# A change to a kernel

A Trainium2 kernel in raw Bass. Each change is traced through the code before it is run; then its result is given, and at the end why.

## The inputs

From the reference program:

~~~python
kernel_name = 'mk_pixart_seq_d4_seqx_r4_d05e4d'
~~~

The reference program's inputs, by name, type and shape:

~~~text
x: float32 [2, 1024, 256]
ctx_1024: float32 [2, 64, 256]
cond_1024: float32 [2, 256]
L0_xcond_Wq: float32 [256, 256]
L0_xcond_bq: float32 [256]
L0_xcond_Wkv: float32 [256, 512]
L0_xcond_bkv: float32 [512]
L0_xcond_Wp: float32 [256, 256]
L0_xcond_bp: float32 [256]
L0_xcond_Wss_q: float32 [256, 512]
L0_xcond_bss_q: float32 [512]
L0_xcond_Wss_kv: float32 [256, 512]
L0_xcond_bss_kv: float32 [512]
L1_xcond_ln_gamma: float32 [256]
L1_xcond_ln_beta: float32 [256]
L1_xcond_Wq: float32 [256, 256]
L1_xcond_Wk: float32 [256, 256]
L1_xcond_Wv: float32 [256, 256]
L1_xcond_router_W: float32 [768, 3]
L1_xcond_router_b: float32 [3]
L1_xcond_e_w1: float32 [3, 768, 512]
L1_xcond_e_b1: float32 [3, 512]
L1_xcond_e_w2: float32 [3, 512, 256]
L1_xcond_e_b2: float32 [3, 256]
L1_xcond_gate_w1: float32 [768, 256]
L1_xcond_gate_b1: float32 [256]
L1_xcond_gate_w2: float32 [256, 256]
L1_xcond_gate_b2: float32 [256]
L1_xcond_out_w: float32 [256, 256]
L1_xcond_out_b: float32 [256]
L2_xcond_W_mod: float32 [256, 1536]
L2_xcond_b_mod: float32 [1536]
L2_xcond_W_qkv: float32 [256, 768]
L2_xcond_b_qkv: float32 [768]
L2_xcond_W_proj: float32 [256, 256]
L2_xcond_b_proj: float32 [256]
L2_xcond_W_qc: float32 [256, 256]
L2_xcond_b_qc: float32 [256]
L2_xcond_W_kvc: float32 [256, 512]
L2_xcond_b_kvc: float32 [512]
L2_xcond_W_cproj: float32 [256, 256]
L2_xcond_b_cproj: float32 [256]
L2_xcond_W_mlp1: float32 [256, 1024]
L2_xcond_b_mlp1: float32 [1024]
L2_xcond_W_mlp2: float32 [1024, 256]
L2_xcond_b_mlp2: float32 [256]
L3_xcond_w_ada: float32 [256, 2304]
L3_xcond_b_ada: float32 [2304]
L3_xcond_w_qkv: float32 [256, 768]
L3_xcond_b_qkv: float32 [768]
L3_xcond_w_so: float32 [256, 256]
L3_xcond_b_so: float32 [256]
L3_xcond_w_q: float32 [256, 256]
L3_xcond_b_q: float32 [256]
L3_xcond_w_kv: float32 [256, 512]
L3_xcond_b_kv: float32 [512]
L3_xcond_w_co: float32 [256, 256]
L3_xcond_b_co: float32 [256]
L3_xcond_w_m1: float32 [256, 2048]
L3_xcond_b_m1: float32 [2048]
L3_xcond_w_m2: float32 [1024, 256]
L3_xcond_b_m2: float32 [256]
~~~

## The kernel

This version passes the check below. Parts that the changes do not touch are left out, as marked.

~~~python
from contextlib import ExitStack
import numpy as np
import concourse.bass as bass
import concourse.mybir as mybir
F32 = mybir.dt.float32
F32R = mybir.dt.float32r
ALU = mybir.AluOpType
ACT = mybir.ActivationFunctionType
X = mybir.AxisListType.X
P = 128
D = 256
KC = D // P
B = 2
L = 1024
T = L // P
NB = 2
TB = T // NB
BLK = TB * P
H = 16
HD = D // H
HC = P // HD
S = 64
SHIFT = 64
E = 3
RH = 512
MC = E * RH // P
HID = 1024
NC_HID = HID // P
TOPK = 16
VS = HD + 1
QK_SCALE = float(HD) ** -0.5
# ... lines 32 to 41 left out
M_HB = 48
N_MC = 62
C_BQ0, C_BP0, C_BK0, C_GAMMA, C_BETA, C_GB2, C_OUTB = range(62, 76, 2)
C_BQ2, C_BK2, C_BQC, C_BKC, C_BCP, C_BM1 = 76, 78, 80, 82, 84, 86
# ... lines 46 to 52 stand in the diff
KA = 4 * HD
N_SPR = 12 * 16
N_MROW = 4 * 16
UNITS = H * T
# ... lines 57 to 62 stand in the diff
    u = n % (2 * T)
    if n < 4 or u == 4:
        return ()
    return {5: (n - 5,), 6: (n - 5,), 7: (n - 5, n - 4)}.get(u, (n - 4,))
def build(nc, out, g):
    es = ExitStack()
    with es:
        base = (nc.sbuf_base + 63) // 64 * 64
        top = [base]
        def at(name, shape, dt, offset):
            return nc.alloc_sbuf_tensor_at(name, shape, dt, offset=offset)
        def keep(name, shape, dt=F32):
            size = int(np.prod(shape[1:])) * 4
            o = top[0]
            top[0] = o + (size + 31) // 32 * 32
            return at(name, shape, dt, o)
        def region(size):
            o = top[0]
            top[0] += size
            return o
        def sem(name):
            return es.enter_context(nc.semaphore(name))
        ident = keep("ident", [P, P])
# ... lines 86 to 91 stand in the diff
        vb2 = keep("vb2", [P, D])
        vb3 = keep("vb3", [P, D])
        rb = keep("rb", [P, E])
        colT = keep("colT", [P, N_COL])
        mod2 = keep("mod2", [P, B, N_MC])
        kT2 = keep("kT2", [P, 3, KC, B, S])
# ... lines 98 to 100 left out
        vw2 = keep("vw2", [P, B, N_VW])
        rc2 = keep("rc2", [P, B, E])
        mod = keep("mod", [P, N_MC])
        v_ctx = keep("v_ctx", [P, 3, HC, 32])
        kw = keep("kw", [P, KC, S + E])
# ... lines 106 to 111 stand in the diff
        mv = keep("mv", [P, NB, TB, 2])
        ve = keep("ve", [P, NB, TB])
        rstd = keep("rstd", [P, NB, TB])
        mx = keep("mx", [P, 2, H])
        mm = keep("mm", [P, 2, 2, T])
        mhl = keep("mhl", [P, 2, 2, 2, T], F32R)
# ... lines 118 to 124 left out
        RC1 = region(34 * 1024)
        RC2 = region(24 * 1024)
        RF = region(48 * 1024)
        assert top[0] <= nc.sbuf_usable_end, (top[0], nc.sbuf_usable_end)
        K1 = 1024
        def weights(start, items):
            made, o = [], start
            for name, shape in items:
                made.append(at(name, shape, F32, o))
                o += (int(np.prod(shape[1:])) * 4 + 31) // 32 * 32
            return made, o
# ... lines 136 to 139 left out
        assert e0 <= RC1
        (wproj, wqc, wcp, wm1, wm2, wqkv3, wso, wq3, wco), e1 = weights(RC1, [
            ("wproj", [P, KC, D]), ("wqc", [P, KC, D]), ("wcp", [P, KC, D]), ("wm1", [P, KC, HID]),
            ("wm2", [P, NC_HID, D]), ("wqkv3", [P, KC, 3 * D]), ("wso", [P, KC, D]), ("wq3", [P, KC, D]),
            ("wco", [P, KC, D])])
        assert e1 <= RC2
# ... lines 146 to 159 stand in the diff
        s_xh = at("s_xh", [P, 3, D], F32, RC1 + K1)
        s_mrow = [s_mrow01[:, 0], s_mrow01[:, 1], s_mrow2, s_mrow01[:, 0]]
        xhat = at("xhat", [P, T, D], F32, RF)
        yT = at("yT", [P, NB, KC, BLK], F32, RF)
        qT = at("qT", [P, NB, KC, BLK], F32, RF + 8 * K1)
        oT = at("oT", [P, NB, KC, BLK], F32, RF + 8 * K1)
# ... lines 166 to 171 stand in the diff
        vx = at("vx", [P, HC, 64], F32, RF + 40 * K1)
        o_tok = at("o_tok", [P, 2, D], F32, RF + 42 * K1)
        wprobT = at("wprobT", [P, 2, HC, P], F32, RF + 32 * K1)
        wkblk = at("wkblk", [P, 2, HC, P], F32, RF + 40 * K1)
        vw = at("vw", [P, N_VW], F32R, RC2)
        p1T = at("p1T", [P, NB, BLK], F32R, RC2 + 8 * K1)
# ... lines 178 to 203 left out
        ps = es.enter_context(nc.psum_tensor("ps", [P, 8, 512], F32))
        consts_ld, ident_ld, rows_ld, ctx_ld = sem("consts_ld"), sem("ident_ld"), sem("rows_ld"), sem("ctx_ld")
        s_mod_ld, s_kv_ld, s_l1_ld, rc1_ld = sem("s_mod_ld"), sem("s_kv_ld"), sem("s_l1_ld"), sem("rc1_ld")
        ra_ld, rc2_ld, out_stored = sem("ra_ld"), sem("rc2_ld"), [sem("out_stored0"), sem("out_stored1")]
        x_ld = [sem("x_ld0"), sem("x_ld1")]
        set_pe, set_act, set_dve, set_pool = sem("set_pe"), sem("set_act"), sem("set_dve"), sem("set_pool")
        mrow_done, mrow_copied = sem("mrow_done"), sem("mrow_copied")
        dve_step, ctx_var, ctx_rstd = sem("dve_step"), sem("ctx_var"), sem("ctx_rstd")
        begun = sem("begun")
# ... lines 213 to 223 stand in the diff
        lg_done, lg_sub, lg_exp, lg_ready, lg_turned, pT_made = (sem(n) for n in (
            "lg_done", "lg_sub", "lg_exp", "lg_ready", "lg_turned", "pT_made"))
        g1_done, g1_ready, g2_done, gT_ready, pbc_done, pbc_ready = (sem(n) for n in (
            "g1_done", "g1_ready", "g2_done", "gT_ready", "pbc_done", "pbc_ready"))
        ot_turned, passed = sem("ot_turned"), sem("passed")
        fill_ld, spread_ld, mrow_ld = sem("fill_ld"), [sem(f"spread_ld{i}") for i in range(4)], [sem("mrow_ld0"), sem("mrow_ld1")]
        h1_done, h1_act, h1_ready, w2_done, rT_ready = (sem(n) for n in (
            "h1_done", "h1_act", "h1_ready", "w2_done", "rT_ready"))
        h2_done, h2_ready, w22_done = sem("h2_done"), sem("h2_ready"), sem("w22_done")
        h3_done, h3_read, h3_ready, w32_done = sem("h3_done"), sem("h3_read"), sem("h3_ready"), sem("w32_done")
        v_done, v_ready, v2_clear = sem("v_done"), sem("v_ready"), sem("v2_clear")
        ring_ready, ring_read, hi_ready, lo_ready, full_done, full_ready = (sem(n) for n in (
            "ring_ready", "ring_read", "hi_ready", "lo_ready", "full_done", "full_ready"))
        st_ready, st_read, pv2_done, acc_read, mt_ready = (sem(n) for n in (
            "st_ready", "st_read", "pv2_done", "acc_read", "mt_ready"))
        w_hi, w_split, hs_lo, h2_lo = sem("w_hi"), sem("w_split"), sem("hs_lo"), sem("h2_lo")
        qk3_done, qk3_ready, v3_done, v3_ready, v3_clear = (sem(n) for n in (
            "qk3_done", "qk3_ready", "v3_done", "v3_ready", "v3_clear"))
        wk_ready, ws_ready, ws_read, wp_exp, wp_turned, wpT_ready, wpv_done, wo_ready = (sem(n) for n in (
            "wk_ready", "ws_ready", "ws_read", "wp_exp", "wp_turned", "wpT_ready", "wpv_done", "wo_ready"))
        block = es.enter_context(nc.Block())
        def rows(a):
# ... lines 246 to 252 left out
        def load_rows(eng, first, last):
            r = 0
            for i, name in enumerate(vectors):
# ... lines 256 to 263 left out
                if first <= i < last:
                    eng.dma_start(s_rows[r:r + n, :], a[0:n * P].rearrange("(n p) -> n p", p=P)).then_inc(rows_ld, 16)
# ... lines 266 to 268 left out
        def _(sp):
            sp.dma_start(s_ctx[:, :], g["ctx_1024"].rearrange("b s d -> (b s) d")).then_inc(ctx_ld, 16)
            sp.dma_start(ident[:, :], g["c_ident"]).then_inc(ident_ld, 16)
            load_rows(sp, 0, len(vectors))
            for tile, name in ((s_q1, "L1_xcond_Wq"), (s_k1, "L1_xcond_Wk"), (s_v1, "L1_xcond_Wv")):
                sp.dma_start(tile[:, :, :], rows(g[name])).then_inc(s_l1_ld, 16)
            for e in range(E):
                sp.dma_start(s_ev[:, e, :, :], rows(g["L1_xcond_e_w1"][e, D:2 * D, :])).then_inc(s_l1_ld, 16)
                sp.dma_start(s_an[:, e, :, :], rows(g["L1_xcond_e_w1"][e, 2 * D:3 * D, :])).then_inc(s_l1_ld, 16)
            for tile, name, part in ((s_gev, "L1_xcond_gate_w1", 1), (s_gan, "L1_xcond_gate_w1", 2),
                                     (s_rev, "L1_xcond_router_W", 1), (s_ran, "L1_xcond_router_W", 2)):
                sp.dma_start(tile[:, :, :], rows(g[name][part * D:(part + 1) * D, :])).then_inc(s_l1_ld, 16)
            sp.dma_start(head_mask[:, :], g["c_head_mask"]).then_inc(consts_ld, 16)
# ... lines 282 to 287 stand in the diff
            for i, name in enumerate(("L0_xcond_bkv", "L2_xcond_b_kvc", "L3_xcond_b_kv")):
                sp.dma_start(s_vb[:, i, :], g[name][D:2 * D].unsqueeze(0).broadcast_to([P, D])).then_inc(consts_ld, 16)
            sp.dma_start(b2[:, :], g["L1_xcond_e_b2"]).then_inc(consts_ld, 16)
            def load_ra():
                for tile, name in ((wq0, "L0_xcond_Wq"), (wp0, "L0_xcond_Wp"), (wg2, "L1_xcond_gate_w2"),
                                   (wout, "L1_xcond_out_w")):
                    sp.dma_start(tile[:, :, :], rows(g[name])).then_inc(ra_ld, 16)
                sp.dma_start(wqk2[:, :, :], rows(g["L2_xcond_W_qkv"][:, 0:2 * D])).then_inc(ra_ld, 16)
                sp.dma_start(wv2[:, :, :], rows(g["L2_xcond_W_qkv"][:, 2 * D:3 * D])).then_inc(ra_ld, 16)
                for e in range(E):
                    sp.dma_start(w1[:, e, :, :], rows(g["L1_xcond_e_w1"][e, 0:D, :])).then_inc(ra_ld, 16)
                sp.dma_start(wg1[:, :, :], rows(g["L1_xcond_gate_w1"][0:D, :])).then_inc(ra_ld, 16)
                sp.dma_start(kw[:, :, S:], rows(g["L1_xcond_router_W"][0:D, :])).then_inc(ra_ld, 16)
                sp.dma_start(w2[:, :, :], g["L1_xcond_e_w2"].rearrange("e (k p) n -> p (e k) n", p=P)).then_inc(ra_ld, 16)
            load_ra()
            def load_x0(b):
                sp.dma_start(x[:, 0:TB, :], g["x"][b, SHIFT:SHIFT + BLK, :].rearrange("(t p) d -> p t d", p=P)).then_inc(x_ld[0], 16)
            def sequence(b, more):
                xb = g["x"][b, :, :]
                sp.wait_ge(out_stored[1], b * 48 + 1)
                sp.dma_start(x[:, TB:T - 1, :], xb[SHIFT + BLK:L - SHIFT, :].rearrange("(t p) d -> p t d", p=P)).then_inc(x_ld[1], 16)
# ... lines 309 to 312 left out
                sp.dma_start(w3a[:, :, :], rows(g["L3_xcond_w_m1"])).then_inc(rc2_ld, 16)
                sp.dma_start(w3b[:, :, :], rows(g["L3_xcond_w_m2"])).then_inc(rc2_ld, 16)
# ... lines 315 to 335 left out
        def _(pe):
            def linear(bank, w, m, src):
                for c in range(KC):
                    ins = pe.matmul(ps[:, bank, :], w[:, c, m * P:(m + 1) * P], src[:, c, :],
                                    start=c == 0, stop=c == KC - 1)
                return ins
# ... lines 342 to 432 left out
            with pe.Fori(0, B) as b:
                def ln(i, k, bank=None):
                    pe.wait_ge(xhat_ready, b * 2 * N_LN + 2 * i + k + 1)
                    turn_block(k, xhat, bank).then_inc(ln_turned, 1)
                def query(i, k, ln_i, w):
                    pe.wait_ge(hT_ready, b * (2 * N_LN + 2) + ln_i + k + 1)
                    linear(4 * k + 2, w, 0, hT[:, k])
                    linear(4 * k + 3, w, 1, hT[:, k]).then_inc(q_done, 1)
                def residual(i, k, turn, w=None, o_wait=None, src=oT, bank=None):
                    if not turn:
                        bank = 4 * k + 2 if bank is None else bank
                        pe.wait_ge(*o_wait)
                        linear(bank, w, 0, src[:, k])
                        linear(bank + 1, w, 1, src[:, k]).then_inc(y_done, 1)
                    else:
                        bank = 4 * k if bank is None else bank
                        pe.wait_ge(yT_ready, b * 2 * N_RES + 2 * i + k + 1)
                        for t in range(TB):
                            for c in range(KC):
                                ins = pe.transpose(ps[:, bank + t // 2, t % 2 * D + c * P:t % 2 * D + (c + 1) * P],
# ... lines 453 to 514 stand in the diff
                context_attention(0, 0, 0, wq0, 0, wp0)
                def evidence_scores(k):
                    pe.wait_ge(hT_ready, b * (2 * N_LN + 2) + 2 + k + 1)
                    for t in range(TB):
# ... lines 519 to 535 left out
                def add_evidence(k):
# ... lines 537 to 539 left out
                    for t in range(TB):
                        rows, cols = slice(t * P, (t + 1) * P), slice(MC * P + D, MC * P + D + E)
# ... lines 542 to 605 left out
                def values(k):
                    pe.wait_ge(hT_ready, b * (2 * N_LN + 2) + 4 + k + 1)
                    for t in range(TB):
                        for c in range(KC):
                            ins = pe.matmul(ps[:, 4 * k + 2 + t // 2, t % 2 * D:(t % 2 + 1) * D], hT[:, k, c, t * P:(t + 1) * P],
                                            wv2[:, c, :], start=c == 0, stop=c == KC - 1)
                    ins.then_inc(v_done, 1)
# ... lines 613 to 648 left out
                def turn_maxima(p):
                    bank = take_key()
                    pe.wait_ge(mt_ready, b * NP + p + 1)
                    pe.transpose(ps[0:4 * T, bank, 0:P], mhl[:, p % 2, :, :, :].rearrange("p e i t -> p (e i t)").bitcast(F32), ident[:, :]).then_inc(st_ready, 1)
                def key_scores(p, u, half):
                    kc, e = u // 2, u % 2
                    r = slice(64 * e, 64 * e + KA)
                    bank = take_key()
                    entry_of[2 * T * p + u] = keys[0]
                    pe.matmul(ps[:, bank, :], kx[r, p % 4, kc * P:(kc + 1) * P], qx[r, p % 4, half * 512:(half + 1) * 512],
                              start=True, stop=True).then_inc(st_ready, 1)
# ... lines 660 to 826 left out
                residual(5, 0, True)
                residual(5, 1, False, wso, (wo_ready, u0 + N_UNIT))
                t0 = b * T
                def top_scores(t):
# ... lines 831 to 837 stand in the diff
                        ins = pe.matmul(ps[:, c, :], qT[:, t // TB, c, t % TB * P:(t % TB + 1) * P],
                                        kblk[:, c, :, :].rearrange("p h s -> p (h s)"), start=True, stop=True)
                    ins.then_inc(ts_ready, 1)
                def top_turn(t):
                    pe.wait_ge(top_ready, t0 + t + 1)
                    if t == 0:
                        pe.wait_ge(qT_ready, b * 2 * N_Q + 6)
                    else:
                        pe.wait_ge(toT_ready, t0 + t)
                    for half in range(2):
                        if half and t:
                            pe.wait_ge(to_ready, t0 + t)
# ... lines 850 to 852 left out
                def top_values(t):
                    pe.wait_ge(tpT_ready, t0 * 2 + 2 * t + 2)
# ... lines 855 to 857 left out
                def top_turn_outputs(t):
                    pe.wait_ge(to_ready, t0 + t + 1)
# ... lines 860 to 939 left out
        def _(act):
# ... lines 941 to 952 left out
            for bb in range(B):
                for c in range(KC):
                    col = C_COND + bb * KC + c
# ... lines 956 to 980 left out
            for tile, name in ((wproj, "L2_xcond_W_proj"), (wqc, "L2_xcond_W_qc"), (wcp, "L2_xcond_W_cproj"),
                               (wm1, "L2_xcond_W_mlp1"), (wm2, "L2_xcond_W_mlp2"), (wqkv3, "L3_xcond_w_qkv"),
                               (wso, "L3_xcond_w_so"), (wq3, "L3_xcond_w_q"), (wco, "L3_xcond_w_co")):
                act.dma_start(tile[:, :, :], rows(g[name])).then_inc(rc1_ld, 16)
            with act.Fori(0, B) as b:
                act.wait_ge(begun, b + 1)
                def ln(i, k, cols, bank=None):
                    bank = 4 * k if bank is None else bank
                    act.wait_ge(ln_turned, b * 2 * N_LN + 2 * i + k + 1)
                    for c in range(KC):
                        if cols is None:
                            ins = act.activation(hT[:, k, c, :], ps[:, bank + c, :], ACT.Copy)
                        else:
                            table, scale, bias = cols
# ... lines 995 to 997 left out
                    ins.then_inc(hT_ready, 1)
                def query(i, k, col):
                    act.wait_ge(q_done, b * 2 * N_Q + 2 * i + k + 1)
                    for c in range(KC):
                        ins = affine(qT[:, k, c, :], ps[:, 4 * k + 2 + c, :], 1.0, colT[:, col + c:col + c + 1])
                    ins.then_inc(qT_ready, 1)
                def residual(k, bank, scale, bias):
                    for c in range(KC):
                        ins = affine(yT[:, k, c, :], ps[:, bank + c, :], 1.0 if scale is None else mod[:, scale + c:scale + c + 1],
# ... lines 1007 to 1042 stand in the diff
                    act.wait_ge(p1_sub, b * NB + k + 1)
                    act.activation(p1[:, k, :, 0, :], p1[:, k, :, 0, :], ACT.Exp, scale=L1_SCALE).then_inc(p1_exp, 1)
                def evidence_turned(k):
                    act.wait_ge(p1_turned, b * NB + k + 1)
                    act.activation(p1T[:, k, :], ps[:, 4 * k, :], ACT.Copy).then_inc(p1T_hi, 1)
# ... lines 1048 to 1052 left out
                for k in range(NB):
                    act.wait_ge(lg_sub, b * NB + k + 1)
                    act.activation(lg[:, k, :, :], lg[:, k, :, :], ACT.Exp).then_inc(lg_exp, 1)
# ... lines 1056 to 1060 left out
                for k in range(NB):
                    act.wait_ge(lg_turned, b * NB + k + 1)
                    act.activation(pT[:, k, :], ps[0:E, 4 * k + 3, :], ACT.Copy).then_inc(pT_made, 1)
# ... lines 1064 to 1114 left out
                def outputs(p):
                    act.wait_ge(pv2_done, b * T * NP + T * p + T)
                    if p >= 2:
                        act.wait_ge(ring_ready, u0 + turned[p - 2])
                    act.activation(accS[:, p % 2, :], ps[:, 7, :], ACT.Copy).then_inc(acc_read, 1)
# ... lines 1120 to 1122 left out
                for qk in range(2):
                    col = (C_BQ2, C_BK2)[qk] + 1
# ... lines 1125 to 1205 left out
                t0 = b * T
# ... lines 1207 to 1211 left out
                def exp(t):
                    act.wait_ge(top_sub, t0 + t + 1)
                    act.activation(prob3[:, t % 3, :], prob3[:, t % 3, :], ACT.Exp, scale=QK_SCALE).then_inc(top_exp, 1)
# ... lines 1215 to 1226 left out
                def hidden(n):
# ... lines 1228 to 1233 left out
                    col = C_BM13 + NC_HID + m
# ... lines 1235 to 1285 left out
        def _(dve):
            steps = [0]
            def link(ins):
                steps[0] += 1
                ins.then_inc(dve_step, 1)
                dve.wait_ge(dve_step, steps[0])
# ... lines 1292 to 1295 left out
            dve.tensor_scalar(s_st[:, 9:10], s_st[:, 7:8], EPS6, None, ALU.add).then_inc(ctx_var, 1)
            dve.wait_ge(ctx_rstd, 1)
            for v in range(2):
                dve.tensor_scalar(s_xh[:, v, :], s_ctx[:, :], s_st[:, 6:7], s_st[:, 10 + v:11 + v], ALU.subtract, ALU.mult)
# ... lines 1300 to 1308 stand in the diff
            def plus_biases(first, bank, lot, lots, chunks):
                n = lots * chunks
                rows = ps[:, bank, :].rearrange("p (q i s) -> p s i q", q=4, i=4)
                return dve.tensor_tensor(mod2[:, :, first:first + n].rearrange("p b (i q) -> p b i q", q=chunks),
                                         rows[:, 0:B, lot:lot + lots, 0:chunks],
# ... lines 1314 to 1361 left out
            with dve.Fori(0, B) as b:
                dve.sem_clear(dve_step)
                steps[0] = 0
                def statistics(i, k):
                    for t in range(TB):
                        ins = dve.bn_stats(st[:, k, t, :], x[:, TB * k + t, :])
                    link(ins)
                    for t in range(TB):
                        ins = dve.bn_aggr(mv[:, k, t, :], st[:, k, t, :])
                    link(ins)
                    dve.tensor_scalar(ve[:, k, :], mv[:, k, :, 1], EPS5 if i < 2 else EPS6, None, ALU.add).then_inc(ve_ready, 1)
                def normalise(i, k):
                    dve.wait_ge(rstd_ready, b * 2 * N_LN + 2 * i + k + 1)
# ... lines 1375 to 1377 left out
                def residual(i, k, bank=None):
                    bank = 4 * k if bank is None else bank
                    dve.wait_ge(y_turned, b * 2 * N_RES + 2 * i + k + 1)
                    return dve.tensor_tensor(x[:, TB * k:TB * (k + 1), :].rearrange("p t d -> p (t d)"),
                                             x[:, TB * k:TB * (k + 1), :].rearrange("p t d -> p (t d)"),
                                             ps[:, bank:bank + 2, :].rearrange("p a n -> p (a n)"), ALU.add)
                def residual_norm(i):
# ... lines 1385 to 1388 left out
                    statistics(i + 1, 1)
                    normalise(i + 1, 1)
                def build_keys(i):
                    for c in range(KC):
                        dve.tensor_tensor(kblk[:, c, :, :], kT[:, i, c, :].unsqueeze(1).broadcast_to([P, HC, S]),
# ... lines 1394 to 1399 stand in the diff
                    r = rs[:, t % 2 * H:(t % 2 + 1) * H].rearrange("p (j a) -> p j a", a=2)
                    link(dve.reciprocal(r, o[:, :, 2 * HD:2 * HD + 2]))
                    if t >= 2:
                        dve.wait_ge(turned, u0 + t - 1)
# ... lines 1404 to 1431 stand in the diff
                dve.wait_ge(set_act, 4)
                dve.tensor_copy(mod[:, :], mod2[:, b, :])
                dve.tensor_copy(v_ctx[:, :, :, :], v_ctx2[:, b, :, :, :])
                dve.tensor_copy(kT[:, :, :, :], kT2[:, :, :, b, :])
                dve.tensor_copy(kw[:, :, 0:S], kw2[:, :, b, :])
                dve.tensor_copy(rc[:, :], rc2[:, b, :]).then_inc(begun, 1)
                dve.wait_ge(begun, b + 1)
# ... lines 1439 to 1445 stand in the diff
                statistics(1, 1)
                def evidence(k):
                    return ps[:, 4 * k + 3, 0:TB * (S + E)].rearrange("p (t n) -> p t n", n=S + E)
                def evidence_centre(k):
# ... lines 1450 to 1452 left out
                    dve.tensor_tensor(p1[:, k, :, 0, :], sc, r1m[:, k, :].unsqueeze(2).broadcast_to([P, TB, S]), ALU.subtract).then_inc(p1_sub, 1)
# ... lines 1454 to 1460 left out
                def evidence_lo(k):
                    dve.wait_ge(p1T_hi, b * NB + k + 1)
                    dve.tensor_tensor(p1lo[:, k, :], ps[0:S, 4 * k, :], p1T[0:S, k, :].bitcast(F32), ALU.subtract).then_inc(p1T_ready, 1)
# ... lines 1464 to 1519 left out
                def low_parts(qk):
                    dve.wait_ge(hi_ready, b * 2 * KC + qk + 1)
                    col = (C_BQ2, C_BK2)[qk]
                    dve.scalar_tensor_tensor(dense[2 * qk + 1][:, :], place(), colT[:, col:col + 1], dense[2 * qk][:, :].bitcast(F32),
                                             ALU.add, ALU.subtract).then_inc(ring_read, 1)
                def query_maximum(p, u):
                    e, t = 1 - u % 2, u // 2
                    return dve.tensor_reduce(mm[:, p % 2, e, t:t + 1], place(), X, ALU.max).then_inc(ring_read, 1)
                def maxima(p):
                    dve.wait_ge(ring_read, u0 + uses[0])
                    link(dve.tensor_copy(mhl[:, p % 2, :, 0, :], mm[:, p % 2, :, :]))
                    dve.tensor_tensor(mhl[:, p % 2, :, 1, :], mm[:, p % 2, :, :], mhl[:, p % 2, :, 0, :].bitcast(F32), ALU.subtract).then_inc(mt_ready, 1)
# ... lines 1532 to 1542 left out
                for n in range(-LEAD, UNITS):
                    (p, u), m = divmod(n, 2 * T), n + LEAD
                    q, at_m = divmod(m, 2 * T)
                    if m < UNITS:
                        query_maximum(q, at_m)
                        if at_m == 2 * T - 1:
                            maxima(q)
                    if u == 13 and p >= 1:
# ... lines 1551 to 1557 stand in the diff
                def tokens_lo(k):
                    dve.wait_ge(hT_ready, b * (2 * N_LN + 2) + 10 + k + 1)
                    dve.tensor_tensor(hs[:, k, 1, :, :], hT[:, k, :, :], hs[:, k, 0, :, :].bitcast(F32), ALU.subtract).then_inc(hs_lo, 1)
                def hidden_lo(n):
                    dve.wait_ge(h2_ready, n0 + n + 1)
                    dve.tensor_tensor(gelus[1][:, n % 4, :], gelu[:, n % 4, :], gelus[0][:, n % 4, :].bitcast(F32), ALU.subtract).then_inc(h2_lo, 1)
# ... lines 1564 to 1622 left out
                t0 = b * T
# ... lines 1624 to 1655 left out
                def divide(t):
                    outputs(t, 3, t0, tpv_done, to_turned, to_ready)
# ... lines 1658 to 1720 left out
        def _(pool):
# ... lines 1722 to 1727 left out
            with pool.Fori(0, B) as b:
# ... lines 1729 to 1800 left out
                for u in range(N_UNIT):
# ... lines 1802 to 1806 left out
                    pool.tensor_tensor(wkblk[:, u % 2, :, :], kT3[:, t // TB, c, t % TB * P:(t % TB + 1) * P].unsqueeze(1).broadcast_to([P, HC, P]),
                                       head_mask[:, :].unsqueeze(2).broadcast_to([P, HC, P]), ALU.mult).then_inc(wk_ready, 1)
                ln(6)
                t0 = b * T
                def centre(t):
                    pool.wait_ge(top_marked, t0 + t + 1)
                    sc = prob3[:, t % 3, :].rearrange("p (h s) -> p h s", s=S)
                    pool.tensor_tensor(sc, sc, m8[:, t % 2, :, 0].unsqueeze(2).broadcast_to([P, H, S]), ALU.subtract).then_inc(top_sub, 1)
# ... lines 1815 to 1820 left out
def constants():
    row = np.arange(P)
    head_mask = (row[:, None] // HD == np.arange(HC)).astype(np.float32)
    ones_ctx = (row[:, None] // S == np.arange(64 - 2 * HD)).astype(np.float32)
    ones_win = np.zeros((P, 2, 2 * HD), np.float32)
    ones_win[:, 0, :HD] = 1
    ones_win[:, 1, HD:] = 1
    fill = np.zeros((2, HD, 4, L), np.float32)
# ... lines 1829 to 1835 stand in the diff
    from concourse.bass_utils import run_bass_kernel_spmd
    arrays = {n: np.ascontiguousarray(np.asarray(a)) for n, a in inputs.items()}
    arrays.update(constants())
    nc = bacc.Bacc("TRN2", target_bir_lowering=False, num_devices=1)
    handles = {n: nc.dram_tensor(f"in_{n}_dram", a.shape, mybir.dt.from_np(a.dtype), kind="ExternalInput") for n, a in arrays.items()}
# ... lines 1841 to 1846 left out
~~~

## The check

Each version is built for the chip and then run in the instruction-level simulator with its race detector on. The run must end, and the outputs must be finite and agree with the reference within bounds. A version can fail by a data race, a semaphore race, a deadlock, NaN or inf, wrong values, a read of memory that it has not written, or a refusal by the build. The simulator fills memory that was never written with NaN and refuses most reads of bytes that still belong to an earlier tile.

## Change 1, to the kernel above

~~~diff
--- before.py
+++ after.py
@@ -46,7 +46,7 @@
 C_BQ3, C_BK3, C_BQ3C, C_BK3C, C_BM13 = 94, 96, 98, 100, 102
 C_COND = 118
 N_COL = 122
-N_LN, N_Q, N_RES, N_CA = 8, 3, 8, 3
+N_LN, N_Q, N_RES = 8, 3, 8
 NP = H // 2
 N_RING = 2 + H * T + NP
 N_KEY = 4 * T * NP + NP
@@ -57,6 +57,7 @@
 LEAD = 22
 N_RA = 12 * 16
 N_UNIT = T * KC
+N_CU = NB * KC
 def key_entries(p):
     return 2 * max(0, 2 * T * (p + 1) + 2 - LEAD) + p + 1
 def bursts_of(n):
@@ -86,6 +87,10 @@
         head_mask = keep("head_mask", [P, HC])
         ones_ctx = keep("ones_ctx", [P, 32])
         ones_win = keep("ones_win", [P, 2, 32])
+        ones_pair = keep("ones_pair", [P, 2 * HD])
+        parity = keep("parity", [P, 2])
+        minus_max = keep("minus_max", [P, KC, P])
+        mxw = keep("mxw", [P, T, P])
         minus_half = keep("minus_half", [P, TB])
         sel3 = keep("sel3", [E, E, P])
         b2 = keep("b2", [E, D])
@@ -106,6 +111,8 @@
         kT = keep("kT", [P, 3, KC, S])
         rc = keep("rc", [P, E])
         x = keep("x", [P, T, D])
+        s_silu = at("s_silu", [P, KC, 32], F32, top[0])
+        s_cond = at("s_cond", [P, KC, 32], F32, top[0] + 256)
         hT = keep("hT", [P, NB, KC, BLK])
         s_st = at("s_st", [P, 16], F32, top[0])
         st = keep("st", [P, NB, TB, 6])
@@ -146,14 +153,14 @@
         (w3a, w3b), e2 = weights(RC2, [("w3a", [P, KC, 2 * HID]), ("w3b", [P, NC_HID, D])])
         assert e2 <= RF
         (s_mrow01, s_mrow2, s_ss_q, s_ss_kv, s_mod, s_ada, s_kv0, s_q1, s_k1, s_v1, s_ev, s_an, s_gev, s_gan, s_rev, s_ran, s_kvc, s_kv3,
-         s_rows, s_ctxT, s_k1T, s_wqT, s_vT, s_crep, s_vb, s_silu, s_cond), e3 = weights(RC1, [
+         s_rows, s_ctxT, s_k1T, s_wqT, s_vT, s_crep, s_vb), e3 = weights(RC1, [
              ("s_mrow01", [P, 2, 512]), ("s_mrow2", [P, 512]), ("s_ss_q", [P, KC, 2 * D]), ("s_ss_kv", [P, KC, 2 * D]), ("s_mod", [P, KC, 6 * D]),
              ("s_ada", [P, KC, 9 * D]), ("s_kv0", [P, KC, 2 * D]), ("s_q1", [P, KC, D]), ("s_k1", [P, KC, D]),
              ("s_v1", [P, KC, D]), ("s_ev", [P, E, KC, RH]), ("s_an", [P, E, KC, RH]), ("s_gev", [P, KC, D]),
              ("s_gan", [P, KC, D]), ("s_rev", [P, KC, E]), ("s_ran", [P, KC, E]), ("s_kvc", [P, KC, 2 * D]),
              ("s_kv3", [P, KC, 2 * D]), ("s_rows", [P, P]),
              ("s_ctxT", [P, 3, KC, B, 2, S]), ("s_k1T", [P, KC, B * S]), ("s_wqT", [P, KC, D]),
-             ("s_vT", [P, KC, B, 2, S]), ("s_crep", [P, KC, B, P]), ("s_vb", [P, 3, D]), ("s_silu", [P, KC, 32]), ("s_cond", [P, KC, 32]),
+             ("s_vT", [P, KC, B, 2, S]), ("s_crep", [P, KC, B, P]), ("s_vb", [P, 3, D]),
              ])
         assert e3 <= nc.sbuf_usable_end, e3
         s_ctx = at("s_ctx", [P, D], F32, RC1)
@@ -166,6 +173,10 @@
         ring = at("ring", [P, 4, BLK], F32, RF + 16 * K1)
         kblk = at("kblk", [P, KC, HC, S], F32, RF + 16 * K1)
         rs = at("rs", [P, BLK], F32, RF + 20 * K1)
+        kpair = at("kpair", [P, KC, 2, S], F32, RF + 16 * K1)
+        rs2 = at("rs2", [P, 2, BLK], F32, RF + 20 * K1)
+        ctxT = at("ctxT", [P, 2, 4, BLK], F32, RF + 24 * K1)
+        maxT = at("maxT", [P, NB, BLK], F32, RF + 42 * K1)
         m8 = at("m8", [P, 2, H, TOPK], F32, RF + 22 * K1)
         prob = at("prob", [P, 2, 1024], F32, RF + 24 * K1)
         probT = at("probT", [P, 2, HC, P], F32, RF + 32 * K1)
@@ -213,11 +224,10 @@
         ve_ready, rstd_ready, xhat_ready = sem("ve_ready"), sem("rstd_ready"), sem("xhat_ready")
         ln_turned, hT_ready = sem("ln_turned"), sem("hT_ready")
         q_done, qT_ready = sem("q_done"), sem("qT_ready")
-        kblk_ready, s_ready, s_read, p_exp, p_turned, pT_ready = (sem(n) for n in (
-            "kblk_ready", "s_ready", "s_read", "p_exp", "p_turned", "pT_ready"))
+        kblk_ready, kpair_ready, cm_ready, cm_read, cm_turned, maxT_ready, cs_ready, cs_exp, cpv_done, co_ready = (sem(n) for n in (
+            "kblk_ready", "kpair_ready", "cm_ready", "cm_read", "cm_turned", "maxT_ready", "cs_ready", "cs_exp", "cpv_done", "co_ready"))
         ts_ready, ts_read, top_marked, top_sub, top_exp, top_ready, tp_turned, tpT_ready, tpv_done, to_ready, to_turned, toT_ready = (sem(n) for n in (
             "ts_ready", "ts_read", "top_marked", "top_sub", "top_exp", "top_ready", "tp_turned", "tpT_ready", "tpv_done", "to_ready", "to_turned", "toT_ready"))
-        pv_done, o_ready, o_turned, oT_ready = sem("pv_done"), sem("o_ready"), sem("o_turned"), sem("oT_ready")
         y_done, yT_ready, y_turned, x_final = sem("y_done"), sem("yT_ready"), sem("y_turned"), sem("x_final")
         p1s_done, p1_sub, p1_exp, p1_ready, p1_turned, p1T_hi, p1T_ready, vw_hi, vw_ready = (sem(n) for n in (
             "p1s_done", "p1_sub", "p1_exp", "p1_ready", "p1_turned", "p1T_hi", "p1T_ready", "vw_hi", "vw_ready"))
@@ -282,6 +292,9 @@
             sp.dma_start(ones_ctx[:, :], g["c_ones_ctx"]).then_inc(consts_ld, 16)
             sp.dma_start(ones_win[:, :, :], g["c_ones_win"]).then_inc(consts_ld, 16)
             sp.dma_start(sel3[:, :, :], g["c_sel3"]).then_inc(consts_ld, 16)
+            sp.dma_start(ones_pair[:, :], g["c_ones_pair"]).then_inc(consts_ld, 16)
+            sp.dma_start(parity[:, :], g["c_parity"]).then_inc(consts_ld, 16)
+            sp.dma_start(minus_max[:, :, :], g["c_minus_max"]).then_inc(consts_ld, 16)
             for tile, name, a, z in ((vb2, "L2_xcond_b_qkv", 2 * D, 3 * D), (vb3, "L3_xcond_b_qkv", 2 * D, 3 * D),
                                      (rb, "L1_xcond_router_b", 0, E)):
                 sp.dma_start(tile[:, :], g[name][a:z].unsqueeze(0).broadcast_to([P, z - a])).then_inc(consts_ld, 16)
@@ -453,62 +466,75 @@
                                                    yT[:, k, c, t * P:(t + 1) * P], ident[:, :])
                         ins.then_inc(y_turned, 1)
                 def context_attention(i, norm, col, wq, step, w):
-                    u0 = b * 2 * T + T * i
-                    def scores(t):
-                        if t % TB == 0:
-                            pe.wait_ge(qT_ready, b * 2 * N_Q + 2 * i + t // TB + 1)
-                        if t == 0:
-                            pe.wait_ge(kblk_ready, b * N_CA + i + 1)
-                        if t >= 2:
-                            pe.wait_ge(s_read, u0 + t - 1)
-                        for c in range(KC):
-                            ins = pe.matmul(ps[:, 2 * (t % 2) + c, :], qT[:, t // TB, c, t % TB * P:(t % TB + 1) * P],
-                                            kblk[:, c, :, :].rearrange("p h s -> p (h s)"), start=True, stop=True)
-                        ins.then_inc(s_ready, 1)
-                    def turn(t):
-                        pe.wait_ge(p_exp, u0 + t + 1)
-                        if t:
-                            pe.wait_ge(pT_ready, u0 + t)
-                        for j in range(HC):
-                            ins = pe.transpose(ps[:, 4 + j // 4, j % 4 * P:(j % 4 + 1) * P], prob[:, t % 2, j * P:(j + 1) * P], ident[:, :])
-                        ins.then_inc(p_turned, 1)
-                    def values(t):
-                        pe.wait_ge(pT_ready, u0 + t + 1)
-                        if t == 0:
-                            pe.wait_ge(qT_ready, b * 2 * N_Q + 2 * i + 2)
+                    t0, h0, u0 = b * T + T // 2 * i, b * 2 * NB + NB * i, b * 2 * N_CU + N_CU * i
+                    def token_scores(j):
+                        if j % 2:
+                            pe.wait_ge(cm_read, t0 + j)
+                        for t in range(2 * j, 2 * j + 2):
+                            for c in range(KC):
+                                for r in range(4):
+                                    rows, o = slice(32 * r, 32 * r + 32), t % 2 * D + c * P
+                                    ins = pe.matmul(ps[:, 4 * (j // 2) + r, o:o + P], qT[rows, t // TB, c, t % TB * P:(t % TB + 1) * P],
+                                                    kpair[rows, c, :, :].rearrange("p h s -> p (h s)"), start=True, stop=True)
+                        ins.then_inc(cm_ready, 1)
+                    def turn_maxima(k):
+                        pe.wait_ge(cm_read, t0 + 2 * (k + 1))
+                        for t in range(TB):
+                            ins = pe.transpose(ps[:, 6 * k, t * P:(t + 1) * P], mxw[:, TB * k + t, :], ident[:, :])
+                        ins.then_inc(cm_turned, 1)
+                    def key_scores(u):
+                        k, c = u // KC, u % KC
+                        if u:
+                            pe.wait_ge(cs_exp, 2 * (u0 + u))
                         else:
-                            pe.wait_ge(o_ready, u0 + t)
-                        for j in range(HC):
-                            ins = pe.matmul(ps[:, 6, 64 * j:64 * (j + 1)], probT[:, t % 2, j, :], vx[:, j, :], start=True, stop=True)
-                        ins.then_inc(pv_done, 1)
-                    def turn_outputs(t):
-                        pe.wait_ge(o_ready, u0 + t + 1)
-                        if t:
-                            pe.wait_ge(oT_ready, u0 + t)
-                        for c in range(KC):
-                            ins = pe.transpose(ps[:, 7, t % 2 * D + c * P:t % 2 * D + (c + 1) * P], o_tok[:, t % 2, c * P:(c + 1) * P], ident[:, :])
-                        ins.then_inc(o_turned, 1)
+                            pe.wait_ge(maxT_ready, h0 + 1)
+                        for r in range(4):
+                            rows = slice(32 * r, 32 * r + 32)
+                            pe.matmul(ps[:, r, :], kpair[rows, c, :, :].rearrange("p h s -> p (h s)"), qT[rows, k, c, :], start=True, stop=False)
+                        if u == KC:
+                            pe.wait_ge(maxT_ready, h0 + NB)
+                        for r in range(4):
+                            rows = slice(32 * r, 32 * r + 32)
+                            ins = pe.matmul(ps[:, r, :], minus_max[rows, c, :], maxT[rows, k, :], start=False, stop=True)
+                        ins.then_inc(cs_ready, 1)
+                    def values(u):
+                        bank = (4, 6, 4, 0)[u]
+                        pe.wait_ge(cs_exp, 2 * (u0 + u) + 2)
+                        if u == 0:
+                            pe.wait_ge(cm_read, t0 + T // 2)
+                        if u == 2:
+                            pe.wait_ge(co_ready, u0 + 1)
+                        for sums in range(2):
+                            for r in range(4):
+                                ins = pe.matmul(ps[32 * r:32 * r + 32, bank + sums, :], ones_pair[:, :] if sums else v_ctx[:, i, 4 * (u % KC) + r, :],
+                                                ctxT[:, u % 2, r, :], start=True, stop=True)
+                        ins.then_inc(cpv_done, 1)
                     ln(norm, 0)
                     query(i, 0, col, wq)
                     ln(norm, 1)
-                    scores(0)
-                    scores(1)
-                    query(i, 1, col, wq)
-                    for t in range(T + 2):
-                        if t + 2 < T:
-                            scores(t + 2)
-                        if t < T:
-                            turn(t)
-                        if 1 <= t <= T:
-                            values(t - 1)
-                        if t >= 2:
-                            turn_outputs(t - 2)
-                        if t == T - 2:
-                            pe.wait_ge(s_read, u0 + T - 1)
-                            residual(step, 0, False, w, (oT_ready, u0 + TB), bank=0)
-                        if t == T - 1:
-                            residual(step, 0, True)
-                    residual(step, 1, False, w, (oT_ready, u0 + T))
+                    pe.wait_ge(qT_ready, b * 2 * N_Q + 2 * i + 1)
+                    pe.wait_ge(kpair_ready, b * 2 + i + 1)
+                    token_scores(0)
+                    pe.wait_ge(hT_ready, b * (2 * N_LN + 2) + col + 2)
+                    linear(6, wq, 0, hT[:, 1])
+                    token_scores(1)
+                    linear(7, wq, 1, hT[:, 1]).then_inc(q_done, 1)
+                    turn_maxima(0)
+                    pe.wait_ge(qT_ready, b * 2 * N_Q + 2 * i + 2)
+                    token_scores(2)
+                    key_scores(0)
+                    token_scores(3)
+                    key_scores(1)
+                    turn_maxima(1)
+                    values(0)
+                    key_scores(2)
+                    values(1)
+                    key_scores(3)
+                    values(2)
+                    residual(step, 0, False, w, (co_ready, u0 + 2), bank=6)
+                    values(3)
+                    residual(step, 0, True, bank=2)
+                    residual(step, 1, False, w, (co_ready, u0 + 4), bank=4)
                     ln(step + 1, 0)
                 pe.wait_ge(ra_ld, b * N_RA + N_RA)
                 pe.wait_ge(begun, b + 1)
@@ -831,7 +857,7 @@
                     if t % TB == 0:
                         pe.wait_ge(qT_ready, b * 2 * N_Q + 4 + t // TB + 1)
                     if t == 0:
-                        pe.wait_ge(kblk_ready, b * N_CA + 3)
+                        pe.wait_ge(kblk_ready, b + 1)
                     else:
                         pe.wait_ge(ts_read, t0 + t)
                     for c in range(KC):
@@ -1007,36 +1033,30 @@
                                      bias[:, c:c + 1])
                     ins.then_inc(yT_ready, 1)
                 def context_attention(i, norm, norm_cols, col, done, scale, bias, next_ln, cols):
-                    u0 = b * 2 * T + T * i
-                    def exp(t):
-                        act.wait_ge(s_read, u0 + t + 1)
-                        act.activation(prob[:, t % 2, :], prob[:, t % 2, :], ACT.Exp, scale=QK_SCALE).then_inc(p_exp, 1)
-                    def copy(t):
-                        act.wait_ge(p_turned, u0 + t + 1)
-                        if t >= 2:
-                            act.wait_ge(pv_done, u0 + t - 1)
-                        act.activation(probT[:, t % 2, :, :], ps[:, 4:6, :].rearrange("p a (j q) -> p (a j) q", q=P), ACT.Copy).then_inc(pT_ready, 1)
-                    def outputs(t):
-                        act.wait_ge(o_turned, u0 + t + 1)
-                        act.activation(oT[:, t // TB, :, t % TB * P:(t % TB + 1) * P], ps[:, 7, t % 2 * D:(t % 2 + 1) * D].rearrange("p (c q) -> p c q", c=KC),
-                                       ACT.Copy).then_inc(oT_ready, 1)
+                    h0, u0 = b * 2 * NB + NB * i, b * 2 * N_CU + N_CU * i
+                    def maxima(k):
+                        act.wait_ge(cm_turned, h0 + k + 1)
+                        act.activation(maxT[:, k, :], ps[:, 6 * k, :], ACT.Copy).then_inc(maxT_ready, 1)
+                    def exp(u):
+                        act.wait_ge(cs_ready, u0 + u + 1)
+                        if u >= 2:
+                            act.wait_ge(cpv_done, u0 + u - 1)
+                        for r in range(0, 4, 2):
+                            act.activation(ctxT[:, u % 2, r:r + 2, :], ps[:, r:r + 2, :], ACT.Exp, scale=QK_SCALE).then_inc(cs_exp, 1)
                     ln(norm, 0, norm_cols)
                     query(i, 0, col)
                     ln(norm, 1, norm_cols)
+                    query(i, 1, col)
+                    maxima(0)
                     exp(0)
-                    query(i, 1, col)
-                    for t in range(T + 2):
-                        if t + 1 < T:
-                            exp(t + 1)
-                        if t < T:
-                            copy(t)
-                        if t >= 2:
-                            outputs(t - 2)
-                        if t == T - 2:
-                            act.wait_ge(y_done, b * 12 + done + 1)
-                            residual(0, 0, scale, bias)
+                    exp(1)
+                    maxima(1)
+                    exp(2)
+                    exp(3)
+                    act.wait_ge(y_done, b * 12 + done + 1)
+                    residual(0, 6, scale, bias)
                     act.wait_ge(y_done, b * 12 + done + 2)
-                    residual(1, 6, scale, bias)
+                    residual(1, 4, scale, bias)
                     ln(next_ln, 0, cols)
                 context_attention(0, 0, (mod, M_SC_Q, M_SH_Q), C_BQ0, 0, None, colT[:, C_BP0:C_BP0 + KC], 1, (colT, C_GAMMA, C_BETA))
                 def evidence_exp(k):
@@ -1300,9 +1320,10 @@
             dve.tensor_copy(s_xh[:, 2, :], s_ctx[:, :]).then_inc(set_dve, 1)
             dve.wait_ge(set_pe, 1)
             dve.tensor_copy(colT[:, :], ps[:, 0, 0:N_COL]).then_inc(set_dve, 1)
-            dve.wait_ge(consts_ld, 11 * 16)
+            dve.wait_ge(consts_ld, 14 * 16)
             dve.wait_ge(ident_ld, 16)
             dve.tensor_copy(filler[:, :].rearrange("p (a q) -> p a q", q=P), ident[:, :].unsqueeze(1).broadcast_to([P, TB, P]))
+            dve.memset(mxw[:, :, :], 0.0)
             link(dve.memset(v_ctx2[:, :, :, :, :], 0.0))
             dve.wait_ge(set_dve, 2)
             dve.wait_ge(set_pe, 3)
@@ -1394,6 +1415,11 @@
                                                 head_mask[:, :].unsqueeze(2).broadcast_to([P, HC, S]), ALU.mult)
                     dve.tensor_copy(vx[:, :, 0:2 * HD], v_ctx[:, i, :, :])
                     dve.tensor_copy(vx[:, :, 2 * HD:], ones_ctx[:, :].unsqueeze(1).broadcast_to([P, HC, 64 - 2 * HD])).then_inc(kblk_ready, 1)
+                def pair_keys(i):
+                    for c in range(KC):
+                        ins = dve.tensor_tensor(kpair[:, c, :, :], kT[:, i, c, :].unsqueeze(1).broadcast_to([P, 2, S]),
+                                                parity[:, :].unsqueeze(2).broadcast_to([P, 2, S]), ALU.mult)
+                    ins.then_inc(kpair_ready, 1)
                 def outputs(t, bank, u0, done, turned, ready):
                     dve.wait_ge(done, u0 + t + 1)
                     o = ps[:, bank, :].rearrange("p (j c) -> p j c", j=HC)
@@ -1404,28 +1430,25 @@
                     dve.tensor_tensor(o_tok[:, t % 2, :].rearrange("p (j a d) -> p j a d", j=HC, a=2), o[:, :, 0:2 * HD].rearrange("p j (a d) -> p j a d", a=2),
                                       r.unsqueeze(3).broadcast_to([P, HC, 2, HD]), ALU.mult).then_inc(ready, 1)
                 def context_attention(i, step):
-                    u0 = b * 2 * T + T * i
-                    def heads(t):
-                        return ps[:, 2 * (t % 2):2 * (t % 2) + 2, :].rearrange("p a (h s) -> p (a h) s", s=S)
-                    def centre(t):
-                        dve.wait_ge(s_ready, u0 + t + 1)
-                        link(dve.tensor_reduce(mx[:, t % 2, :], heads(t), X, ALU.max))
-                        if t >= 2:
-                            dve.wait_ge(p_turned, u0 + t - 1)
-                        dve.tensor_tensor(prob[:, t % 2, :].rearrange("p (h s) -> p h s", s=S), heads(t),
-                                          mx[:, t % 2, :].unsqueeze(2).broadcast_to([P, H, S]), ALU.subtract).then_inc(s_read, 1)
-                    def divide(t):
-                        outputs(t, 6, u0, pv_done, o_turned, o_ready)
-                    centre(0)
-                    centre(1)
-                    for t in range(T + 1):
-                        if t + 2 < T:
-                            centre(t + 2)
-                        if t >= 1:
-                            divide(t - 1)
-                        if t == T - 1:
-                            link(residual(step, 0))
-                            statistics(step + 1, 0)
+                    t0, u0 = b * T + T // 2 * i, b * 2 * N_CU + N_CU * i
+                    def maximum(j):
+                        dve.wait_ge(cm_ready, t0 + j + 1)
+                        for t in range(2 * j, 2 * j + 2):
+                            bank, o = 4 * (j // 2), t % 2 * D
+                            ins = dve.tensor_reduce(mxw[:, t, :].rearrange("p (r n) -> p r n", r=4)[:, :, 0:4],
+                                                    ps[:, bank:bank + 4, o:o + D].rearrange("p r (h s) -> p r h s", s=S), X, ALU.max)
+                        ins.then_inc(cm_read, 1)
+                    def divide(u):
+                        bank = (4, 6, 4, 0)[u]
+                        dve.wait_ge(cpv_done, u0 + u + 1)
+                        link(dve.reciprocal(rs2[:, u % 2, :], ps[:, bank + 1, :]))
+                        dve.tensor_tensor(oT[:, u // KC, u % KC, :], ps[:, bank, :], rs2[:, u % 2, :], ALU.mult).then_inc(co_ready, 1)
+                    for j in range(T // 2):
+                        maximum(j)
+                    for u in range(N_CU):
+                        divide(u)
+                    link(residual(step, 0, 2))
+                    statistics(step + 1, 0)
                     normalise(step + 1, 0)
                 dve.wait_ge(x_ld[0], b * 16 + 16)
                 statistics(0, 0)
@@ -1439,7 +1462,7 @@
                 normalise(0, 0)
                 dve.wait_ge(x_ld[1], b * 48 + 48)
                 statistics(0, 1)
-                build_keys(0)
+                pair_keys(0)
                 normalise(0, 1)
                 context_attention(0, 0)
                 link(residual(0, 1))
@@ -1551,7 +1574,7 @@
                         finish(p - 1)
                 finish(NP - 1)
                 assert uses[0] == N_RING
-                build_keys(1)
+                pair_keys(1)
                 residual_norm(2)
                 context_attention(1, 3)
                 n0 = b * NB * NC_HID
@@ -1829,7 +1852,15 @@
     fill[1, 0:2] = -1
     sel3 = np.zeros((E, E, P), np.float32)
     sel3[np.arange(E), np.arange(E)] = 1
-    return {"c_ident": np.eye(P, dtype=np.float32), "c_head_mask": head_mask, "c_ones_ctx": ones_ctx,
+    ones_pair = (row[:, None] // S == np.arange(2 * HD) // HD).astype(np.float32)
+    parity = (row[:, None] // HD % 2 == np.arange(2)).astype(np.float32)
+    minus_max = np.zeros((P, KC, 2, S), np.float32)
+    for c in range(KC):
+        for odd in range(2):
+            minus_max[2 * c + odd::32, c, odd] = -1
+    minus_max = minus_max.reshape(P, KC, P)
+    return {"c_ones_pair": ones_pair, "c_parity": parity, "c_minus_max": minus_max,
+            "c_ident": np.eye(P, dtype=np.float32), "c_head_mask": head_mask, "c_ones_ctx": ones_ctx,
             "c_ones_win": ones_win, "c_fill": fill, "c_sel3": sel3}
 def kernel(**inputs):
     import concourse.bacc as bacc
~~~

### Trace

1. The hunks in order, contents only.
 - Constants: `N_CA` goes, `N_CU = NB * KC` = 4 comes.
 - New `keep` tiles: `ones_pair` 128 B, `parity` 32 B padded, `minus_max` 1024 B, `mxw` 4096 B.
 - `s_silu` and `s_cond` (256 B each) move from the RC1 list to the first 512 B of `hT`.
 - RF overlays: `kpair` 16-17K, `rs2` 20-24K, `ctxT` 24-40K, `maxT` 42-46K.
 - Semaphores: `kblk_ready` stays, nine old ones go, nine new ones come.
 - Three more loads on `consts_ld`.
 - PE, ACT and DVE: `context_attention` rewritten; the top-k wait becomes `kblk_ready, b + 1`.
 - DVE: wait `14 * 16`, memset of `mxw`, and `pair_keys(0)`, `pair_keys(1)` in place of `build_keys`.
 - `constants()` gains three arrays.

2. Space. The `weights` list from RC1 without the two moved tiles comes to 109120 B; with them it was 109632 B. RC1 to the end of RF is 106 KiB = 108544 B, so `e3` is the tighter assert, 576 B past `top[0]`. Persistent tiles grow by 5280 B and `e3` grows by 4768 B net. The RA size and several `keep` lines are left out, so the total cannot be formed.

3. `consts_ld`. Loads before: four constants, `vb2`, `vb3`, `rb`, three `s_vb`, `b2` = 11. Three more make 14, and DVE waits `14 * 16`. PE reads `ones_pair` and `minus_max` with no such wait of its own, but only after `kpair_ready` and `cm_read`, which DVE raises after that wait. Any other wait on `consts_ld` is in left-out lines.

4. Head layout. `HD` = 16, so partition 32r+16a+d of chunk c is head 8c+2r+a. `kpair[rows, c]` keeps parity a in columns a*64..; K = 32 rows then give exactly that head. `token_scores` puts c at `t % 2 * D + c * P`, so the h of `"p r (h s) -> p r h s"` is 2c+a. The maximum lands in `mxw` column 32r+2c+a, and after the transpose in `maxT` row 32r+2c+a. `minus_max[2 * c + odd::32, c, odd] = -1` picks that row for those 64 keys. The unused columns are zero by the memset, so no NaN meets a zero weight. The layout agrees.

5. Values. `v_ctx[:, i, 4 * (u % KC) + r, :]` is pair j = 4c+r, heads 2j and 2j+1 = 8c+2r+a. `ctxT` partitions are (a, s), matching the old `probT`. Output partitions 32r+16a+d are the features of chunk c. `ones_pair` gives each head's sum over the same 16 rows. `divide` multiplies bank by reciprocal of bank+1: one PSUM input, one SBUF input. The maximum is subtracted before `scale=QK_SCALE`, as before. Correct.

6. PSUM flags. Could row tiles collide? The Trainium skill (PSUM) says that different row tiles must not write one bank at the same time. In `token_scores` and `key_scores` tile r always goes to bank 4*(j//2)+r or r, so each tile has its own bank; the second `start=False` pass uses the same tile and bank. In `values` four column tiles with full K share a bank on disjoint quadrants, which is allowed, and `start=True` clears only its own quadrant. No other write enters banks 0-3 between the `start=True` scores and the `minus_max` matmul.

7. PSUM order in `context_attention(0)`, b=0.
 - `token_scores(0)`, banks 0-3: banks 0,1 were read by ACT `ln(0,0)`, banks 2,3 by `query(0,0)`; PE waits `qT_ready` 1, the later of them.
 - `linear(6)` waits `hT_ready` 2. `token_scores(1)` waits `cm_read` 1. `turn_maxima(0)`, bank 0, waits `cm_read` 2.
 - `token_scores(2)`, banks 4-7: `hT_ready` 2 closes 4,5; `qT_ready` 2 closes 6,7.
 - `key_scores(0)`: `maxT_ready` 1 closes bank 0, `cm_read` 2 closes 1-3.
 - `token_scores(3)`: `cm_read` 3. `key_scores(1)`: `cs_exp` 2, both halves of exp(0).
 - `turn_maxima(1)`, bank 6: `cm_read` 4. `values(0)`, banks 4,5: the same wait.
 - `key_scores(2)`: `cs_exp` 4 and `maxT_ready` 2. `values(1)` on 6,7 follows, so ACT has left bank 6.
 - `key_scores(3)`: `cs_exp` 6. `values(2)` on 4,5: `co_ready` 1.
 - `residual` on 6,7: `co_ready` 2. `values(3)` on 0,1: `cs_exp` 8, which also frees 2,3 for the turned residual.
 - `residual(step, 1)` on 4,5: `co_ready` 4.

8. Bank changes at the ends. ACT reads 6 then 4 (`residual(0, 6, ...)`, `residual(1, 4, ...)`), DVE reads 2 for block 0; all match PE. The later `residual(0, 1, True)` falls back to bank 4, the same banks ACT is reading. It waits for `yT_ready` of block 1, raised by that read's last instruction, so 4,5 are free. `ln(step + 1, 0)` writes 0,1 only after `xhat_ready`, which follows divide(3) on DVE.

9. Counts for b=1, i=1: `t0` = 12, `h0` = 6, `u0` = 12. Per attention there are 4 `cm_ready`, 4 `cm_read`, 2 `cm_turned`, 2 `maxT_ready`, 4 `cs_ready`, 8 `cs_exp`, 4 `cpv_done`, 4 `co_ready`; three earlier attentions give 12, 6, 12 and 24 for `cs_exp`. `kpair_ready` is waited at 4, the fourth increment. `kblk_ready` now rises once per b, for the top-k layer, and is waited at b+1. Each semaphore has one incrementing engine.

10. Deadlock? ACT order: maxima(0), exp(0), exp(1), maxima(1), exp(2), exp(3). exp(1) needs `key_scores(1)`, which needs exp(0) and maximum(2). maxima(1) needs `turn_maxima(1)`, after `key_scores(1)`. exp(2) waits `cpv_done` u0+1; `values(0)` precedes `key_scores(2)`. exp(3) needs `values(1)`, before `key_scores(3)`. DVE finishes all maxima before divide(0), and PE asks for no `co_ready` before `values(2)`. No cycle.

11. SBUF overlays. `oT` and `qT` share RF+8K. Does divide(0) overwrite `qT[:, 0, 0]` too early? It waits for `values(0)`, after `key_scores(0)` and all token scores. In general divide(u) overwrites exactly the slice `key_scores(u)` read. `ctxT[u % 2]` is rewritten only after `cpv_done` u0+u-1. `kpair` sits inside the old `kblk` bytes and is written at the same places. `mxw` and `maxT` are rewritten only after PE events later than their reads.

12. New bytes in use during context attention: RF+22..24K and RF+44..46K. `wkblk` covers 44-46K, but its readers are PE instructions ahead of `cm_turned`. `m8` covers 22-24K; DVE has waited for its own accesses to it before divide, and Pool's reads feed `top_sub` work that ends before PE continues. Placements in the block before `ps` are left out and cannot be checked. `s_silu` in `hT` is setup data; `hT` is first written by ACT after `begun`. Whether another setup tile lies there is also left out.

13. Vector hazards: `link(dve.reciprocal(...))` gives the wait that the Trainium skill (VectorE) requires for a same-engine read after write. `kT` is read after `dve.wait_ge(begun, b + 1)`. The `tensor_reduce` takes 3 free dimensions in PSUM and writes SBUF. Operand starts at partitions 0/32/64/96 are legal for the row tiles here, which have 32 rows.

14. Weighing. Every printed access closes. The riskiest new access is DVE writing `oT` over `qT`, closed by `dve.wait_ge(cpv_done, u0 + u + 1)`; next is ACT's bank 6 read against `values(1)`, closed by `pe.wait_ge(maxT_ready, h0 + NB)`. What remains is space and left-out placements. The forecast is a pass.

Verdict before the run: it passes the check (chance of passing: 80 in 100).

### Result

The version passed the check. It also gave the right result on a Trainium2 chip.

## Why change 1 passed

A near version failed with a data race:

~~~text
PsumBankConflict: PSUM bank conflict (core 0): DVE READ(ps) and the earlier PE WRITE(ps) both use PSUM bank 0, partitions 0-31, and nothing orders them: the earlier instruction is PE instruction #148 and engine DVE is only synchronized with PE instructions through #143.
Prior Instruction I-535 :  PE Matmult out=[dt.float32@ps_set+384:[[4096, 128], [1, 128]]] in=[dt.float32@kpair_147_set+128:[[256, 32], [1, 128]], dt.float32@qT_142_set+640:[[2048, 32], [1, 128]]] start_tensor_calc=True stop_tensor_calc=True tile_size=(32, 128) tile_position=(0, 0) 
[cut]
~~~

From that version to this one (the hunks that bear on the fault; one other is left out):

~~~diff
--- before.py
+++ after.py
@@ -467,17 +467,17 @@
                         ins.then_inc(y_turned, 1)
                 def context_attention(i, norm, col, wq, step, w):
-                    t0, h0, u0 = b * 2 * T + T * i, b * 2 * NB + NB * i, b * 2 * N_CU + N_CU * i
-                    def token_scores(t):
-                        bank = 4 * (t // TB)
-                        if t % TB >= 2:
-                            pe.wait_ge(cm_read, t0 + t - 1)
-                        for c in range(KC):
-                            for r in range(4):
-                                rows, o = slice(32 * r, 32 * r + 32), t % 2 * D + c * P
-                                ins = pe.matmul(ps[:, bank + r, o:o + P], qT[rows, t // TB, c, t % TB * P:(t % TB + 1) * P],
-                                                kpair[rows, c, :, :].rearrange("p h s -> p (h s)"), start=True, stop=True)
+                    t0, h0, u0 = b * T + T // 2 * i, b * 2 * NB + NB * i, b * 2 * N_CU + N_CU * i
+                    def token_scores(j):
+                        if j % 2:
+                            pe.wait_ge(cm_read, t0 + j)
+                        for t in range(2 * j, 2 * j + 2):
+                            for c in range(KC):
+                                for r in range(4):
+                                    rows, o = slice(32 * r, 32 * r + 32), t % 2 * D + c * P
+                                    ins = pe.matmul(ps[:, 4 * (j // 2) + r, o:o + P], qT[rows, t // TB, c, t % TB * P:(t % TB + 1) * P],
+                                                    kpair[rows, c, :, :].rearrange("p h s -> p (h s)"), start=True, stop=True)
                         ins.then_inc(cm_ready, 1)
                     def turn_maxima(k):
-                        pe.wait_ge(cm_read, t0 + TB * (k + 1))
+                        pe.wait_ge(cm_read, t0 + 2 * (k + 1))
                         for t in range(TB):
                             ins = pe.transpose(ps[:, 6 * k, t * P:(t + 1) * P], mxw[:, TB * k + t, :], ident[:, :])
@@ -516,17 +516,13 @@
                     pe.wait_ge(kpair_ready, b * 2 + i + 1)
                     token_scores(0)
-                    token_scores(1)
                     pe.wait_ge(hT_ready, b * (2 * N_LN + 2) + col + 2)
                     linear(6, wq, 0, hT[:, 1])
-                    token_scores(2)
-                    token_scores(3)
+                    token_scores(1)
                     linear(7, wq, 1, hT[:, 1]).then_inc(q_done, 1)
                     turn_maxima(0)
                     pe.wait_ge(qT_ready, b * 2 * N_Q + 2 * i + 2)
-                    token_scores(4)
-                    token_scores(5)
+                    token_scores(2)
                     key_scores(0)
-                    token_scores(6)
-                    token_scores(7)
+                    token_scores(3)
                     key_scores(1)
                     turn_maxima(1)
@@ -1435,10 +1431,12 @@
                                       r.unsqueeze(3).broadcast_to([P, HC, 2, HD]), ALU.mult).then_inc(ready, 1)
                 def context_attention(i, step):
-                    t0, u0 = b * 2 * T + T * i, b * 2 * N_CU + N_CU * i
-                    def maximum(t):
-                        dve.wait_ge(cm_ready, t0 + t + 1)
-                        bank, o = 4 * (t // TB), t % 2 * D
-                        dve.tensor_reduce(mxw[:, t, :].rearrange("p (r n) -> p r n", r=4)[:, :, 0:4],
-                                          ps[:, bank:bank + 4, o:o + D].rearrange("p r (h s) -> p r h s", s=S), X, ALU.max).then_inc(cm_read, 1)
+                    t0, u0 = b * T + T // 2 * i, b * 2 * N_CU + N_CU * i
+                    def maximum(j):
+                        dve.wait_ge(cm_ready, t0 + j + 1)
+                        for t in range(2 * j, 2 * j + 2):
+                            bank, o = 4 * (j // 2), t % 2 * D
+                            ins = dve.tensor_reduce(mxw[:, t, :].rearrange("p (r n) -> p r n", r=4)[:, :, 0:4],
+                                                    ps[:, bank:bank + 4, o:o + D].rearrange("p r (h s) -> p r h s", s=S), X, ALU.max)
+                        ins.then_inc(cm_read, 1)
                     def divide(u):
                         bank = (4, 6, 4, 0)[u]
@@ -1446,6 +1444,6 @@
                         link(dve.reciprocal(rs2[:, u % 2, :], ps[:, bank + 1, :]))
                         dve.tensor_tensor(oT[:, u // KC, u % KC, :], ps[:, bank, :], rs2[:, u % 2, :], ALU.mult).then_inc(co_ready, 1)
-                    for t in range(T):
-                        maximum(t)
+                    for j in range(T // 2):
+                        maximum(j)
                     for u in range(N_CU):
                         divide(u)
~~~

The place most easily broken is the sharing of one PSUM bank by two token tiles. Tiles 2j and 2j+1 go to the same four banks, at column offsets 0 and 256 (`t % 2 * D`). `maximum` on DVE reads those banks while PE could still be writing the other half.

The passing version prevents this. `token_scores(j)` loops over both tiles before its single `ins.then_inc(cm_ready, 1)`. `maximum(j)` waits for that count, reads both halves, then raises `cm_read` once. `if j % 2: pe.wait_ge(cm_read, t0 + j)` holds the next pair on the same banks, and pair 2 uses banks 4-7.

The near version raised `cm_ready` per tile and issued `token_scores(1)` straight after `token_scores(0)`. The message's write has output offset 384 = 256 + 128, `kpair` +128 and `qT` +640 = 512 + 128, so it is t=1, c=1, r=0. Eight matmuls of tile 0 end at #143, and #148 is the fifth of tile 1. The DVE read is likely `maximum(0)`.

The rule comes from the message and from the PSUM page of the Trainium skill: engines are kept apart per bank and 32-partition quadrant, disjoint columns included. That page gives PSUM_COLLISION on the chip; the near version on a chip is not run.

The trace in hindsight. The forecast was right. Step 7 decided it, with "`token_scores(1)` waits `cm_read` 1" and the counts 2, 3 and 4 after it. It lists overwrites, though, and does not quote the other half of the protection: `cm_ready` rises only after both tiles that share the banks. Step 14 ranks `oT` over `qT` as riskiest, whereas the near version failed at the shared banks. The pass settles the doubts on space (step 2), the left-out placements and the setup tiles in `hT` (step 12) and other `consts_ld` waits (step 3). Those rested on left-out lines, as did the single `kblk_ready` rise per b in step 9.

To carry over. When PE fills a PSUM bank in column pieces that VectorE reads, and does not wait for each read before the next piece, check that the reader's semaphore rises only after the last piece in that bank and 32-partition quadrant, and that the next write there waits for the read; disjoint columns do not help.
